# A change to a kernel

A Trainium2 kernel in raw Bass. Each change is traced through the code before it is run; then its result is given, and at the end why.

## The inputs

The reference program's inputs, by name, type and shape:

~~~text
x: float32 [8, 256, 512]
ctx_2048: float32 [8, 256, 512]
g_xattn: float32 [1]
g_ffn: float32 [1]
L0_xattn_time_decay: float32 [512]
L0_xattn_time_first: float32 [512]
L0_ffn_Wg: float32 [512, 4]
L0_ffn_bg: float32 [4]
L0_ffn_W1: float32 [4, 512, 2048]
L0_ffn_W2: float32 [4, 2048, 512]
~~~

## The kernel

This version passes the check below. Parts that the changes do not touch are left out, as marked.

~~~python
from contextlib import ExitStack
import math
import numpy as np
import concourse.bass as bass
from concourse import mybir
P = 128
BATCH, SEQ, D = 8, 256, 512
N = BATCH * SEQ
E, H, TOPK = 4, 2048, 2
CAP = N // E
TT = N // P
CT = D // P
HT = H // P
ST = CAP // P
SPT = SEQ // P
GROUPS = (1, 2, 2, 2, 1)
NG = len(GROUPS)
FIRST = tuple(SPT * sum(GROUPS[:g]) for g in range(NG + 1))
UNITS = NG * CT
UN = 2 * SEQ
RING = 8
SHIFT = 7.5
# ... lines 23 to 29 left out
EPS = 1e-5
# ... lines 31 to 42 left out
C_ID, C_TRI, C_GRP, C_IOTA, C_TOK, C_RESET, C_ONE, C_LANE = 0, 128, 256, 384, 512, 528, 656, 664
C_ALL = C_LANE + ROUNDS
# ... lines 45 to 48 left out
def tiles_of(g):
    return range(FIRST[g], FIRST[g + 1])
def runs(a, b):
    cuts = [a] + [t for t in range(a + 1, b) if t % RING == 0] + [b]
# ... lines 53 to 66 stand in the diff
    g = step // CT - 1
    if g < 0:
        return []
    k = step % CT
    tiles = tiles_of(g)
    return [tiles[k]] if k < len(tiles) else []
def constant_table():
    t = np.zeros((P, C_ALL), np.float32)
    t[:, C_ID:C_ID + P] = np.eye(P)
    t[:, C_TRI:C_TRI + P] = np.triu(np.ones((P, P)), 1)
    t[:, C_GRP:C_GRP + P] = np.kron(np.ones((Q, Q)), np.kron(np.eye(E), np.ones((LANES, LANES))))
    t[:, C_ONE:C_ONE + LANES] = np.tile(np.eye(LANES), (P // LANES, 1))
    t[:, C_IOTA:C_IOTA + P] = np.arange(P)
    t[:, C_TOK:C_TOK + TT] = np.arange(TT)[None] * P + np.arange(P)[:, None]
# ... lines 81 to 84 left out
def program(nc, x, ctx_in, w1, w2, scalars, consts, out):
    xn2_table = nc.dram_tensor("xn2_table", (N, D), F32, kind="Internal").ap()
# ... lines 87 to 94 left out
    with stack:
        def sb(name, shape, dt=F32):
            return stack.enter_context(nc.sbuf_tensor(name, shape, dt))
        def sem(name):
            return stack.enter_context(nc.semaphore(name))
# ... lines 100 to 103 left out
        cst = sb("cst", [P, C_ALL])
        ident = cst[:, C_ID:C_ID + P]
        tri16 = sb("tri16", [P, P], BF16)
        ones16 = sb("ones16", [P, P], BF16)
# ... lines 108 to 116 left out
        eps = sb("eps", [P, 1])
        chan = sb("chan", [P, 7, CT])
        r2_all = sb("r2_all", [P, TT])
# ... lines 120 to 130 left out
        x_sb = rows[:, :].rearrange("p (t d) -> p t d", t=TT)
# ... lines 132 to 144 left out
        num = part(arena, at, (2, UN))
        rden = part(arena, at, (2, UN))
        y_a = part(arena, at, (2, UN))
        x1t = part(arena, at, (2, CT, UN))
        xn2 = part(arena, at, (RING, D))
        state = part(arena, at, (2, 2 * UN + 8))
        lgt = part(arena, at, (UN,))
        burnt = part(arena, at, (2, H // 2), BF16)
# ... lines 153 to 161 left out
        w2_hi = part(arena, at, (HT, D), F16)
        w2_lo = part(arena, at, (HT, D), F16)
        h_hi = part(arena, at, (HT, CAP), F16)
        h_lo = part(arena, at, (HT, CAP), F16)
        tok = part(arena, at, (ST, D))
# ... lines 167 to 169 left out
        y_c = part(arena, at, (2, D))
        assert at[0] <= 23 * 1024
        spent = h_f[:, :, :].rearrange("p a c -> p (a c)").bitcast(BF16).rearrange("p (a c) -> p a c", a=2)
        hot = part(arena, at, (TT, P), F16)
        assert at[0] <= 24 * 1024
        bn1 = sb("bn1", [P, TT, 6])
        mv1 = sb("mv1", [P, TT, 2])
# ... lines 177 to 184 stand in the diff
        bn2 = sb("bn2", [P, TT - EDGE2[NG - 1], 6])
        mv2 = sb("mv2", [P, TT - EDGE2[NG - 1], 2])
        mhalf = sb("mhalf", [P, TT])
        lg = sb("lg", [P, TT, E])
# ... lines 189 to 201 left out
        group16 = sb("group16", [P, P], F16)
# ... lines 203 to 210 left out
        vals = sb("vals", [P, E, TT, 4], F16)
        rest = sb("rest", [P, E, TT])
# ... lines 213 to 231 left out
        s_cst = sem("constants_landed")
# ... lines 233 to 239 left out
        s_x = [sem(f"x_landed_{k}") for k in range(FIRST[2] // 2 + SPT // 2 + NG - 2)]
        s_c0 = [sem(f"ctx_landed_tile_{k}") for k in range(SPT)]
        s_c = [sem(f"ctx_landed_{k}") for k in range(NG + 1)]
        s_x1st = [sem(f"x1_stored_{g}") for g in range(NG)]
        s_xn2st = [sem(f"xn2_stored_{g}") for g in range(NG)]
# ... lines 245 to 247 left out
        setup_d = sem("setup_dve")
        setup_a = sem("setup_act")
        setup_p = sem("setup_pe")
        s_zero = sem("decay_cleared")
        s_decay = sem("decay_ready")
# ... lines 253 to 258 stand in the diff
        s_ek = sem("ek_rows_ready")
        s_m = sem("m_rows_ready")
        s_kv = sem("m_and_ek_transposed")
# ... lines 262 to 265 left out
        s_num = sem("num_ready")
        s_ln = sem("ln_done")
        s_r = sem("rden_ready")
        s_y = sem("y_ready")
        s_x1t = sem("x1t_ready")
# ... lines 271 to 275 left out
        s_neg2 = sem("neg2_done")
        s_sq2 = sem("squares_summed")
        s_bn2 = sem("bn2_done")
# ... lines 279 to 285 stand in the diff
        b_rsum = sem("softmax_sum_ready")
        b_wide = sem("wide_probs_ready")
        b_lanes = sem("lanes_filled")
# ... lines 289 to 337 left out
        def hold(eng, name):
            eng.sem_inc(passed[name], 1)
# ... lines 340 to 342 left out
        def piece_of(t):
            return t if t < SPT else t // 2 + 1 if t < FIRST[2] else FIRST[2] // 2 + group_of(t) - 1
# ... lines 345 to 350 left out
        def length(u):
            return GROUPS[u // CT] * SEQ
# ... lines 353 to 356 left out
        def _(sp):
            def rows_of(v, first, last):
                return v[:, first:last, :]
            for t in range(SPT):
                sp.dma_start(x_sb[:, t:t + 1, :], rows_of(x_v, t, t + 1)).then_inc(s_x[piece_of(t)], 16)
            sp.dma_start(cst[:, 0:C_TRI], consts[:, 0:C_TRI]).then_inc(s_id, 16)
            sp.wait_ge(s_x[piece_of(SPT - 1)], 16)
            for t in range(FIRST[1], FIRST[2], 2):
                sp.dma_start(x_sb[:, t:t + 2, :], rows_of(x_v, t, t + 2)).then_inc(s_x[piece_of(t)], 16)
            a, b = FIRST[1], FIRST[2]
            sp.dma_start(c_sb[:, a:b, :], rows_of(c_v, a, b)).then_inc(s_c[1], 16)
            sp.dma_start(cst[:, C_TRI:], consts[:, C_TRI:]).then_inc(s_cst, 16)
            a, b = FIRST[2], FIRST[3]
            sp.dma_start(x_sb[:, a:b, :], rows_of(x_v, a, b)).then_inc(s_x[piece_of(a)], 16)
            sp.dma_start(c_sb[:, a:RING, :], rows_of(c_v, a, RING)).then_inc(s_c[2], 16)
            for g in range(3, NG):
                a, b = FIRST[g], FIRST[g + 1]
                sp.dma_start(x_sb[:, a:b, :], rows_of(x_v, a, b)).then_inc(s_x[piece_of(a)], 16)
            start(sp, s_w1, s_w2)
            sp.wait_ge(s_m, FIRST[3] - RING)
            sp.dma_start(c_sb[:, 0:FIRST[3] - RING, :], rows_of(c_v, RING, FIRST[3])).then_inc(s_c[3], 16)
            sp.wait_ge(s_m, FIRST[4] - RING)
            sp.dma_start(c_sb[:, FIRST[3] - RING:FIRST[4] - RING, :], rows_of(c_v, FIRST[3], FIRST[4])).then_inc(s_c[4], 16)
            sp.dma_start(w1_raw[:, :, :], w1_v[:, 0]).then_inc(s_w1, 16)
            sp.wait_ge(s_m, FIRST[5] - RING)
            sp.dma_start(c_sb[:, FIRST[4] - RING:FIRST[5] - RING, :], rows_of(c_v, FIRST[4], FIRST[5])).then_inc(s_c[5], 16)
            def store_x1(g):
                a, b = FIRST[g], FIRST[g + 1]
                sp.wait_ge(s_x1, b)
# ... lines 386 to 392 stand in the diff
                for g in groups:
                    sp.wait_ge(s_x1st[g], 16)
                a, b = k * HT // CT, (k + 1) * HT // CT
                sp.dma_start(w2_raw[:, a:b, :], w2_v[:, 0, a:b, :]).then_inc(s_w2q[k], 16)
            for g in range(NG - 2):
# ... lines 398 to 400 left out
            store_x1(NG - 2)
            store_x1(NG - 1)
            first_w2(1, (2,))
            store_xn2(NG - 2)
            store_xn2(NG - 1)
            first_w2(2, (3,))
            first_w2(3, (4,))
            with sp.Fori(1, E) as e:
                sp.wait_ge(c_w1hi, START + e * CT)
                sp.wait_ge(c_w1lo, START + e * CT)
                sp.dma_start(w1_raw[:, :, :], w1_v[:, bass.ds(e, 1)].rearrange("p a k h -> p (a k) h")).then_inc(s_w1, 16)
                sp.wait_ge(c_w2hi, START + e * HT)
                sp.wait_ge(c_w2lo, START + e * HT)
                sp.dma_start(w2_raw[:, :, :], w2_v[:, bass.ds(e, 1)].rearrange("p a t d -> p (a t) d")).then_inc(s_w2, 16)
        @block.tensor
        def _(pe):
            start(pe, b_prefix, c_tokt, c_h, c_y)
            def kv(u):
                g, ct = u // CT, u % CT
                if u >= 2:
                    pe.wait_ge(s_den if GROUPS[g] > 1 else s_num, u - 1)
                for i, t in enumerate(tiles_of(g)):
                    if ct == 0:
                        pe.wait_ge(s_ek, t + 1)
                    nc.tensor.transpose(pair(u, length(u) + i * P, length(u) + (i + 1) * P), ek[:, t % RING, ct * P:(ct + 1) * P], ident)
                if u >= 2:
                    pe.wait_ge(s_num, u - 1)
# ... lines 428 to 432 left out
            def xt(u):
                g, ct = u // CT, u % CT
                if u >= 1:
                    pe.wait_ge(s_x1t, u)
# ... lines 437 to 439 left out
            def residual_rows(t):
                g = group_of(t)
                part_t = slice((t - FIRST[g]) * P, (t - FIRST[g] + 1) * P)
                pe.wait_ge(s_x1t, CT * (g + 1))
                if 2 <= t < FIRST[NG - 1]:
                    pe.wait_ge(s_x1, t - 1)
                for k in range(CT):
                    last = nc.tensor.transpose(ps[:, PR[t], k * P:(k + 1) * P], x1t[:, g % 2, k, part_t], ident)
                last.then_inc(s_row, 1)
            def router(u):
                g, ct, q = u // CT, u % CT, u // CT % (NG - 1)
                cols = slice(0, length(u)) if g < NG - 1 else slice(UN - length(u), UN)
                pe.wait_ge(s_x1t, u + 1)
                if u == 0:
                    pe.wait_ge(setup_d, 6)
                if u == COPY_AT:
                    pe.wait_ge(s_ltc, 1)
                nc.tensor.matmul(ps[32 * q:32 * q + E, PL, cols], wg_c[:, ct, :], x1t[:, g % 2, ct, 0:length(u)],
# ... lines 458 to 467 left out
            pe.wait_ge(setup_d, 2)
            for k in range(CT):
                last = nc.tensor.matmul(ps[:, PL, 0:E], ones32[:, :], wg_raw[:, k, :], start=k == 0, stop=k == CT - 1)
            last.then_inc(setup_p, 1)
# ... lines 472 to 482 stand in the diff
                residual_rows(t)
            router(UNITS - 1)
            router_rows(1)
            def top_everywhere(count, m, bank):
                pe.wait_ge(c_wtop, START + count)
                nc.tensor.transpose(ps[:, bank, 0:P], wtop[:, m:m + 1].to_broadcast([P, P]), ident).then_inc(c_topt, 1)
            for i in range(TT // Q):
                if i % (TT // Q // 2) == 0:
                    pe.wait_ge(b_wide, i // (TT // Q // 2) + 1)
                last = nc.tensor.transpose(ps[:, 0, i * P:(i + 1) * P], prob_x[:, i, :], ident)
            last.then_inc(b_lanes, 1)
# ... lines 494 to 500 stand in the diff
            pe.wait_ge(b_flags, START + 2)
            f = flags[:, :, :, :].rearrange("p a e t -> p (a e t)")
            nc.tensor.matmul(ps[:, PF, 0:2 * E * TT], tri16[:, :], f, start=True, stop=True).then_inc(b_prefix, 1)
            nc.tensor.matmul(ps[:, PG, 0:2 * E * TT], ones16[:, :], f, start=True, stop=True).then_inc(b_prefix, 1)
# ... lines 505 to 509 left out
            def next_list(e):
                for t in range(TT):
                    if t % (TT // 2) == 0:
                        pe.wait_ge(b_hot, e * 2 + t // (TT // 2) + 3)
                    some = put[:, e + 1, t, :] if isinstance(e, int) else \
                        put[:, bass.ds(e + 1, 1), t, :].rearrange("p a c -> p (a c)")
                    last = nc.tensor.matmul(ps[:, PI, 0:ST * 4], hot[:, t, :], some,
# ... lines 517 to 618 left out
        def _(act):
# ... lines 620 to 626 left out
            def first_scale(t):
                act.wait_ge(s_mv1, t + 1)
                nc.scalar.activation(var1[:, t:t + 1], mv1[:, t, 1:2], ACT.Ln, bias=eps[:, :]).then_inc(s_lnv, 1)
                act.wait_ge(s_lnv, t + 1)
                nc.scalar.activation(r1[:, t:t + 1], var1[:, t:t + 1], ACT.Exp, scale=-0.5).then_inc(s_r0, 1)
            def set_decay(k, part):
                act.wait_ge(s_zero, k + 1)
                v = decay[:, k, part * UN:(part + 1) * UN].rearrange("p (b s) -> p b s", s=SEQ)[:, :, 1:SEQ]
                nc.scalar.activation(v, v, ACT.Identity, bias=chan[:, 1, k:k + 1]).then_inc(s_decay, 1)
            def exp_rows(t):
                if t < SPT:
                    act.wait_ge(s_nb0, t + 1)
                    act.wait_ge(s_r0, t + 1)
                else:
                    act.wait_ge(s_nb, 2 * max(g for g in range(len(EDGE1)) if EDGE1[g] <= t))
                if t >= RING:
                    act.wait_ge(s_kv, CT * (group_of(t - RING) + 1))
                nc.scalar.activation(ek[:, t % RING, :], x_sb[:, t, :], ACT.Exp,
                                     bias=nb1[:, t:t + 1], scale=r1[:, t:t + 1]).then_inc(s_ek, 1)
            act.wait_ge(s_eps, 1)
            first_scale(0)
            nc.scalar.activation(chan[:, 0, :], td[:, 0, :], ACT.Exp).then_inc(setup_a, 1)
            exp_rows(0)
            act.wait_ge(setup_a, 2)
            nc.scalar.activation(chan[:, 1, :], chan[:, 0, :], ACT.Exp, scale=-1.0).then_inc(setup_a, 1)
            first_scale(1)
            act.wait_ge(setup_d, 4)
            nc.scalar.activation(chan[:, 3, :], chan[:, 2, :], ACT.Exp, scale=-1.0).then_inc(setup_a, 1)
            nc.scalar.activation(chan[:, 5, :], chan[:, 4, :], ACT.Exp).then_inc(setup_a, 1)
# ... lines 656 to 660 left out
            def take_rows(t):
                act.wait_ge(s_row, t + 1)
                if t >= FIRST[NG - 1]:
                    act.wait_ge(s_bn2, t - EDGE2[NG - 1] + 1)
                nc.scalar.activation(x_sb[:, t, :], ps[:, PR[t], :], ACT.Copy, accum_out=sum2[:, t:t + 1]).then_inc(s_x1, 1)
            def sum_squares(t):
                act.wait_ge(s_x1, t + 1)
                nc.scalar.activation(neg2[:, t:t + 1], sum2[:, t:t + 1], ACT.Copy, scale=-1.0 / D).then_inc(s_neg2, 1)
# ... lines 669 to 674 stand in the diff
                if u >= 2:
                    act.wait_ge(s_y, u - 1)
                nc.scalar.activation(rden[:, u % 2, cols], den[:, u % 2, cols], ACT.Ln,
                                     scale=chan[:, 5, u % CT:u % CT + 1]).then_inc(s_ln, 1)
                act.wait_ge(s_ln, u + 1)
                nc.scalar.activation(rden[:, u % 2, cols], rden[:, u % 2, cols], ACT.Exp, scale=-1.0).then_inc(s_r, 1)
            def router_copy(part):
# ... lines 682 to 689 stand in the diff
                                     scale=1.0 / H, accum_out=wmax[:, 0, j:j + 1]).then_inc(c_w1sum, 1)
            for u in range(UNITS):
                one_over_den(u)
                if u in (2, 3):
                    set_decay(2 * u - CT, 1)
                    set_decay(2 * u - CT + 1, 1)
                for t in ROWS_IN.get(u, ()):
                    exp_rows(t)
# ... lines 698 to 711 stand in the diff
            nc.scalar.activation(pex[:, :, :], pex[:, :, :], ACT.Exp).then_inc(b_exp, 1)
            for j in range(len(SUMS) + 1, 2 * CT):
                w1_half_row(j)
            def w1_high(e):
                act.wait_ge(c_down, START + 2 * e + 1)
                for k in range(CT):
                    nc.scalar.activation(w1_hi[:, k, :], w1_raw[:, k, :], ACT.Copy, scale=down[:, 0:1]).then_inc(c_w1hi, 1)
            def w1_magnitudes(e):
                act.wait_ge(s_w1, START + (e + 1) * 16)
                act.wait_ge(c_hlo, START + e * HT)
                for k in range(CT):
                    act.wait_ge(c_w1sum, START + 2 * CT + (e - 1) * CT + max(k - 1, 0))
                    nc.scalar.activation(spent[:, k % 2, :], w1_raw[:, k, :], ACT.Abs, scale=1.0 / H,
                                         accum_out=wmax[:, 0, k:k + 1]).then_inc(c_w1sum, 1)
            def w2_magnitudes(e, parts=range(CT)):
# ... lines 727 to 729 left out
                for k in parts:
                    if isinstance(e, int) and e == 0:
                        act.wait_ge(s_w2q[k], 16)
                    some = w2_raw[:, k * HT // CT:(k + 1) * HT // CT, :].rearrange("p a b -> p (a b)")
                    act.wait_ge(c_w2sum, START + e * CT + max(k - 1, 0))
                    nc.scalar.activation(spent[:, k % 2, :], some, ACT.Abs, scale=1.0 / (HT * D // CT),
                                         accum_out=wmax[:, 1, k:k + 1]).then_inc(c_w2sum, 1)
# ... lines 737 to 740 left out
            def gelu_and_w2(e):
                act.wait_ge(c_down, START + 2 * e + 2)
                act.wait_ge(c_y, START + e * ST)
                hold(act, "act")
                with act.Fori(0, HT // HB) as g:
                    for q in range(HB):
                        at = g * HB + q
                        nc.scalar.activation(w2_hi[:, bass.ds(at, 1), :].rearrange("p a d -> p (a d)"),
                                             w2_raw[:, bass.ds(at, 1), :].rearrange("p a d -> p (a d)"),
                                             ACT.Copy, scale=down[:, 1:2]).then_inc(c_w2hi, 1)
                        act.wait_ge(c_h, START + e * HT + at + 1)
                        act.wait_ge(c_hlo, START + e * HT + g * HB + q - HB + 1)
# ... lines 753 to 758 stand in the diff
            w1_high(0)
            w2_magnitudes(0, (2, 3))
            for n in range(CT):
# ... lines 762 to 773 left out
        def _(pool):
            start(pool, c_wall)
            nc.gpsimd.memset(mhalf[:, :], -0.5).then_inc(s_mhalf, 1)
            pool.wait_ge(s_mhalf, 1)
            nc.gpsimd.tensor_scalar(var2[:, :], mhalf[:, :], 1.0, None, ALU.add).then_inc(s_mhalf, 1)
# ... lines 779 to 793 stand in the diff
                elif t < RING:
                    pool.wait_ge(s_c[2], 16)
                else:
                    pool.wait_ge(s_c[group_of(t) + 1 if t >= FIRST[3] else 3], 16)
                pool.wait_ge(s_ek, t + 1)
                if t == SPT:
                    pool.wait_ge(s_m, SPT)
                hold(pool, "pool")
                nc.gpsimd.tensor_tensor(mv[:, t % RING, :], ek[:, t % RING, :], c_sb[:, t % RING, :], ALU.mult).then_inc(s_m, 1)
            def quotient(u):
                cols = slice(0, length(u))
                pool.wait_ge(s_r, u + 1)
                pool.wait_ge(s_num, u + 1)
                if u >= 2:
                    pool.wait_ge(s_x1t, u - 1)
# ... lines 809 to 830 stand in the diff
                hold(pool, "pool")
                nc.gpsimd.tensor_scalar(xn2[:, t % RING, :], x_sb[:, t, :], neg2[:, t:t + 1], r2_all[:, t:t + 1],
                                        ALU.add, ALU.mult).then_inc(s_xn2, 1)
# ... lines 834 to 840 stand in the diff
                    m_rows(t)
# ... lines 842 to 850 stand in the diff
                hold(pool, "pool")
                nc.gpsimd.partition_all_reduce(wall[:, m:m + 1], wtop[:, m:m + 1], P, RMAX).then_inc(c_wall, 1)
            def gather(e):
                pool.wait_ge(b_taken, 2 * e + 1)
                hold(pool, "pool")
# ... lines 856 to 859 left out
            def scatter(e, tiles):
                for s in tiles:
                    pool.wait_ge(c_yout, START + e * ST + s + 1)
                    hold(pool, "pool")
                    nc.gpsimd.indirect_dma_start(out_rows, bass.IndirectOffsetOnAxis(ap=idx[:, e, s:s + 1], axis=0),
                                                 y_c[:, s % 2, :], None,
                                                 bounds_check=N - 1, compute_op=ALU.add).then_inc(c_add[s % 2], 16)
# ... lines 867 to 875 stand in the diff
            nc.gpsimd.memset(none[:, :], 0).then_inc(c_zero, 1)
            pool.wait_ge(c_zero, 1)
            nc.gpsimd.indirect_dma_start(tok[:, 0, :], None, xn2_table, bass.IndirectOffsetOnAxis(ap=none[:, 0:1], axis=0),
# ... lines 879 to 881 left out
            nc.gpsimd.partition_all_reduce(wfirst[:, :], r2_all[:, 0:2], P, RMAX).then_inc(c_first, 1)
# ... lines 883 to 894 left out
        def _(dve):
            nc.vector.memset(eps[:, :], EPS).then_inc(s_eps, 1)
            nc.vector.memset(ones32[:, :], 1.0 / D).then_inc(setup_d, 1)
            nc.vector.memset(ps[:, PL, :], 0.0).then_inc(setup_d, 1)
            def moments(t):
                dve.wait_ge(s_x[piece_of(t)], 16)
                nc.vector.bn_stats(bn1[:, t, :], x_sb[:, t, :]).then_inc(s_bn1, 1)
            def gather_moments(t):
                dve.wait_ge(s_bn1, t + 1)
                nc.vector.bn_aggr(mv1[:, t, :], bn1[:, t, :]).then_inc(s_mv1, 1)
# ... lines 905 to 912 stand in the diff
                                             0.0, ALU.mult, ALU.add).then_inc(s_scan, 1)
            def set_starts(u):
                size = 2 * length(u)
                dve.wait_ge(s_scan, u + 1)
                nc.vector.tensor_copy(starts(state[:, u % 2, 0:size], u), starts(pair(u, 0, size), u)).then_inc(s_fix, 1)
            def sums(u):
                n, size, c = u % 2, length(u), chan[:, 3, u % CT:u % CT + 1]
# ... lines 920 to 922 left out
                nc.vector.scalar_tensor_tensor(den[:, n, 0:size], state[:, n, size:2 * size], c, pair(u, size, 2 * size),
                                               ALU.mult, ALU.add).then_inc(s_den, 1)
                if u >= 2:
                    dve.wait_ge(s_y, u - 1)
                nc.vector.scalar_tensor_tensor(num[:, n, 0:size], state[:, n, 0:size], c, pair(u, 0, size),
                                               ALU.mult, ALU.add).then_inc(s_num, 1)
            def residual(u):
                g, ct, size = u // CT, u % CT, length(u)
                dve.wait_ge(s_y, u + 1)
                dve.wait_ge(s_xt, u + 1)
                if g >= 2:
                    dve.wait_ge(s_row, FIRST[g - 1])
                    dve.wait_ge(s_lgu, CT * (g - 1))
                nc.vector.scalar_tensor_tensor(x1t[:, g % 2, ct, 0:size], y_a[:, u % 2, 0:size], chan[:, 6, ct:ct + 1],
                                               ps[:, PX, 0:size], ALU.mult, ALU.add).then_inc(s_x1t, 1)
            def clear_decay(k):
                nc.vector.memset(decay[:, k, :], 0.0).then_inc(s_zero, 1)
            def first_shift(t):
                dve.wait_ge(s_neg0, t + 1)
                dve.wait_ge(s_r0, t + 1)
                nc.vector.tensor_scalar(nb1[:, t:t + 1], r1[:, t:t + 1], neg2[:, t:t + 1], -SHIFT, ALU.mult, ALU.add).then_inc(s_nb0, 1)
            def negated_mean(t):
                dve.wait_ge(s_mv1, t + 1)
                nc.vector.tensor_scalar(neg2[:, t:t + 1], mv1[:, t, 0:1], -1.0, None, ALU.mult).then_inc(s_neg0, 1)
            def first_m_rows(t):
                dve.wait_ge(s_c0[t], 16)
                dve.wait_ge(s_ek, t + 1)
                nc.vector.tensor_tensor(mv[:, t, :], ek[:, t, :], c_sb[:, t, :], ALU.mult).then_inc(s_m, 1)
# ... lines 951 to 956 left out
            nc.vector.tensor_scalar(chan[:, 2, :], td[:, 1, :], U_LEAST, None, ALU.max).then_inc(setup_d, 1)
            dve.wait_ge(setup_d, 3)
            nc.vector.tensor_scalar(chan[:, 4, :], chan[:, 2, :], 0.0, SHIFT, ALU.min, ALU.add).then_inc(setup_d, 1)
# ... lines 960 to 970 left out
            nc.vector.tensor_scalar(chan[:, 6, :], chan[:, 5, :], tgate[:, 0:1], None, ALU.mult).then_inc(setup_d, 1)
            for u in range(UNITS):
                scan(u)
                for t in STATS.get(u, ()):
                    moments(t)
                set_starts(u)
                for t in STATS.get(u, ()):
                    gather_moments(t)
                sums(u)
                if u > 0:
                    residual(u - 1)
                if u == 0:
                    dve.wait_ge(setup_p, 1)
                    nc.vector.tensor_copy(wg_mean[:, :], ps[:, PL, 0:E]).then_inc(setup_p, 1)
# ... lines 985 to 1001 stand in the diff
                ins.then_inc(b_dve, 1)
                dve.wait_ge(b_dve, steps[0])
            def over_experts(ap):
# ... lines 1005 to 1019 stand in the diff
            step(nc.vector.tensor_tensor(lg[:, inner:TT, :], routed[:, 0, edge:CT],
                                         r2_all[:, inner:TT].unsqueeze(2).to_broadcast([P, SPT, E]), ALU.mult))
            step(nc.vector.tensor_tensor(lg[:, :, :], lg[:, :, :], bg_b.unsqueeze(1).to_broadcast([P, TT, E]), ALU.add))
            step(nc.vector.tensor_reduce(lmax[:, :], lg[:, :, :], AX.X, ALU.max))
            nc.vector.tensor_tensor(pex[:, :, :], lg[:, :, :], over_experts(lmax[:, :]), ALU.subtract).then_inc(b_shift, 1)
            mine = lg[:, :, :].unsqueeze(3).to_broadcast([P, TT, E, E])
            theirs = lg[:, :, :].unsqueeze(2).to_broadcast([P, TT, E, E])
            b4 = beats[:, :, :].rearrange("p t (e j) -> p t e j", e=E)
            step(nc.vector.tensor_tensor(b4, theirs, mine, ALU.is_gt))
            for i in range(1, E):
                nc.vector.tensor_tensor(b4[:, :, i, 0:i], lg[:, :, 0:i], lg[:, :, i:i + 1].to_broadcast([P, TT, i]),
# ... lines 1031 to 1033 left out
            step(nc.vector.tensor_reduce(rank[:, :, :], b4, AX.X, ALU.add))
            dve.wait_ge(b_exp, 1)
            step(nc.vector.scalar_tensor_tensor(pex[:, :, :], rank[:, :, :], float(TOPK), pex[:, :, :], ALU.is_lt, ALU.mult))
            step(nc.vector.tensor_reduce(psum_r[:, :], pex[:, :, :], AX.X, ALU.add))
            nc.vector.reciprocal(psum_r[:, :], psum_r[:, :]).then_inc(b_rsum, 1)
            dve.wait_ge(b_rsum, 1)
            for n in range(2):
                half = slice(n * TT // 2, (n + 1) * TT // 2)
                nc.vector.tensor_tensor(prob_x[:, n * TT // Q // 2:(n + 1) * TT // Q // 2, :]
                                        .rearrange("p i (q e l) -> p (i q) e l", q=Q, e=E),
                                        pex[:, half, :].unsqueeze(3).to_broadcast([P, TT // 2, E, LANES]),
                                        psum_r[:, half].unsqueeze(2).unsqueeze(3).to_broadcast([P, TT // 2, E, LANES]),
                                        ALU.mult).then_inc(b_wide, 1)
            prob_e = prob[:, :, :].rearrange("p t e -> p e t")
# ... lines 1048 to 1054 left out
            def bounded_power(count, m):
                dve.wait_ge(c_wpow, START + count)
                nc.vector.tensor_scalar(wpow[:, m:m + 1], wpow[:, m:m + 1], 2.0 ** -100, 0.125, ALU.max, ALU.mult).then_inc(c_wpow2, 1)
# ... lines 1058 to 1061 left out
            def h_scales(n):
                dve.wait_ge(c_wpow2, START + 2 * n + 1)
                nc.vector.tensor_scalar(h_up[:, :], wpow[:, 0:1], H_LESS, None, ALU.mult).then_inc(c_hsc, 1)
                dve.wait_ge(c_hsc, START + 2 * n + 1)
                nc.vector.reciprocal(h_down[:, :], h_up[:, :]).then_inc(c_hsc, 1)
                dve.wait_ge(c_hsc, START + 2 * n + 2)
            def power_scale(count, m):
                power_of(count, m)
                bounded_power(count, m)
# ... lines 1071 to 1100 stand in the diff
                if r == 0:
                    bound = cst[:, C_LANE:C_LANE + 1]
                else:
                    dve.wait_ge(b_cand, r)
                    bound = cand[:, 0:1].bitcast(F32)
                nc.vector.tensor_scalar(scratch, spread, bound, None, ALU.is_ge, ALU.add, accum_out=cnt[:, 0:1]).then_inc(b_cnt, 1)
# ... lines 1107 to 1114 left out
                nc.vector.tensor_scalar(spot[:, :], cst[:, C_ONE:C_ONE + LANES], cnt[:, 0:1], None, ALU.mult).then_inc(b_spot, 1)
                between(r)
                dve.wait_ge(b_lane_n, r + 1)
                nc.vector.tensor_scalar(reached[:, :], ps[:, PC, 0:LANES], float(CAP), None, ALU.is_ge, ALU.add,
                                        accum_out=steps_up[:, 0:1]).then_inc(b_reached, 1)
                dve.wait_ge(b_reached, r + 1)
                nc.vector.tensor_scalar(digit[:, 0:1], steps_up[:, 0:1], -1.0, float(1 << shift(r)), ALU.add, ALU.mult).then_inc(b_digit, 1)
# ... lines 1122 to 1124 left out
                elif r < ROUNDS - 1:
# ... lines 1126 to 1130 left out
            thr_b = ps[:, PW, 0:E * LANES].rearrange("p (e l) -> p e l", e=E)[:, :, 0:1].to_broadcast([P, E, TT])
            nc.vector.tensor_tensor(flags[:, 0], prob_e, thr_b, ALU.is_gt).then_inc(b_flags, 1)
            nc.vector.tensor_tensor(flags[:, 1], prob_e, thr_b, ALU.is_equal).then_inc(b_flags, 1)
# ... lines 1134 to 1161 left out
            def take_list(e):
# ... lines 1163 to 1167 left out
                nc.vector.scalar_tensor_tensor(kept[:, 1, :], kept[:, 0, :], 1.0 / 2048, lists[:, :, 2], ALU.mult, ALU.add).then_inc(b_p, 1)
                dve.wait_ge(b_p, e * 2 + 2)
                nc.vector.scalar_tensor_tensor(plist[:, e, :], kept[:, 1, :], 1.0 / 2048, lists[:, :, 1], ALU.mult, ALU.add).then_inc(b_taken, 1)
# ... lines 1171 to 1176 left out
            def w1_low(e, parts):
                dve.wait_ge(c_w1hi, START + (e + 1) * CT)
                for q in parts:
                    some = slice(q * CAP, (q + 1) * CAP)
                    nc.vector.scalar_tensor_tensor(w1_lo[:, :, some], w1_raw[:, :, some], down[:, 0:1], w1_hi[:, :, some],
                                                   ALU.mult, ALU.subtract).then_inc(c_w1lo, 1)
            def token_low(done, blocks, bank=PT * 2):
                for k in blocks:
                    dve.wait_ge(c_tokhi, START + done * CT + k + 1)
                    nc.vector.tensor_tensor(tok_lo[:, k, :], ps[:, bank[k], :], tok_hi[:, k, :], ALU.subtract).then_inc(c_toklo, 1)
            def halves_of_h_and_w2(e, first, last):
                hold(dve, "dve")
                with dve.Fori(first, last) as g:
                    for q in range(HB):
                        at = g * HB + q
                        one = bass.ds(at, 1)
# ... lines 1193 to 1195 left out
                        nc.vector.scalar_tensor_tensor(row(w2_lo), row(w2_raw), down[:, 1:2], row(w2_hi),
                                                       ALU.mult, ALU.subtract).then_inc(c_w2lo, 1)
                        dve.wait_ge(c_gelu, START + e * HT + at + 1)
                        nc.vector.tensor_scalar(row(h_hi), h_f[:, q, :], h_down[:, 0:1], None, ALU.mult).then_inc(c_hhi, 1)
                        dve.wait_ge(c_hhi, START + e * HT + at + 1)
                        nc.vector.scalar_tensor_tensor(row(h_lo), h_f[:, q, :], h_down[:, 0:1], row(h_hi),
                                                       ALU.mult, ALU.subtract).then_inc(c_hlo, 1)
# ... lines 1203 to 1219 left out
            for n in range(CT):
                dve.wait_ge(c_tokhi, START + n + 1)
                there = half_pair(n)[1]
# ... lines 1223 to 1275 left out
~~~

## The check

Each version is built for the chip and then run in the instruction-level simulator with its race detector on. The run must end, and the outputs must be finite and agree with the reference within bounds. A version can fail by a data race, a semaphore race, a deadlock, NaN or inf, wrong values, a read of memory that it has not written, or a refusal by the build. The simulator fills memory that was never written with NaN and refuses most reads of bytes that still belong to an earlier tile. The race detector takes semaphore waits and drains, with what follows from them, as order. Queue order serves between TensorE's matmuls and transposes, except in the row-tile case below; on another engine it does not order a compute instruction's write after an earlier compute instruction's read, whatever the distance. It also counts as data races, when nothing orders them, two engines on one PSUM bank and 32-partition quadrant, reads included; two matmuls from different row tiles of one tiling mode into one bank and quadrant; and two Pool instructions in which different Q7 cores both read or both write the same 16 partitions, the cores being counted from each operand's start partition. A wait on an engine's compute instruction covers its earlier compute instructions. Most reads of SBUF or PSUM bytes last written under another tensor's name are refused, padding included.

## Change 1, to the kernel above

~~~diff
--- before.py
+++ after.py
@@ -53,14 +53,16 @@
     return list(zip(cuts[:-1], cuts[1:]))
 def group_of(tile):
     return max(g for g in range(NG) if FIRST[g] <= tile)
-STATS = {0: (2, 3), 1: (4, 5), 2: (6, 7), 3: (8, 9), 4: (10, 11), 5: (12, 13), 8: (14,), 9: (15,)}
-EDGE1 = (0, 2, 4, 6, 10, 14, 16)
-SCALES1 = {0: 1, 1: 2, 3: 3, 5: 4, 9: 5}
+STATS = {0: (2, 3), 1: (4, 5), 2: (6, 7), 3: (8, 9), 4: (10, 11)}
+STATS_A = {4: 12, 7: 13, 8: 14, 10: 15}
+FROM_A = min(STATS_A.values())
+EDGE1 = (0, 2, 4, 6, 10, FROM_A, 14, 16)
+SCALES1 = {0: 1, 1: 2, 3: 3, 5: 4, 8: 5, 11: 6}
 ROWS_IN = {0: (2, 3), 1: (4, 5), 3: (6,), 4: (7,), 5: (8, 9), 6: (10,), 7: (11,), 8: (12,), 9: (13,),
            12: (14,), 13: (15,)}
 SCALES2 = {7: 0, 13: 1, 17: 2}
 NORMS2 = {8: (0,), 9: (1,), 14: (2,), 15: (3,), 16: (4,), 17: (5,), 18: (6,), 19: (7,)}
-SUMS = (10, 11, 14, 15)
+SUMS = (11, 14, 15)
 EDGE2 = (0, 2, 6, 10, 13, 16)
 COPY_AT = CT * (NG - 1)
 def rows_out(step):
@@ -177,8 +179,12 @@
         var1 = sb("var1", [P, TT])
         r1 = sb("r1", [P, TT])
         nb1 = sb("nb1", [P, TT])
+        sum1 = sb("sum1", [P, TT - FROM_A])
+        neg1 = sb("neg1", [P, TT - FROM_A])
+        sq1 = sb("sq1", [P, TT - FROM_A])
         sum2 = sb("sum2", [P, TT])
         neg2 = sb("neg2", [P, TT])
+        nb2 = sb("nb2", [P, TT])
         sq2 = sb("sq2", [P, TT])
         var2 = sb("var2", [P, TT])
         square = sb("square", [P, D], BF16)
@@ -253,6 +259,9 @@
         s_mhalf = sem("mhalf_ready")
         s_bn1 = sem("bn1_done")
         s_mv1 = sem("moments1_ready")
+        s_sum1 = sem("sums1_ready")
+        s_neg1 = sem("means1_negated")
+        s_sq1 = sem("squares1_summed")
         s_var1 = sem("var1_done")
         s_r1 = sem("r1_ready")
         s_nb = sem("shift1_ready")
@@ -279,7 +288,11 @@
         s_mv2 = sem("moments2_ready")
         s_var2 = sem("var2_done")
         s_r2 = sem("r2_ready")
+        s_lnv2 = sem("last_logarithms_ready")
+        s_r2last = sem("last_r2_ready")
         s_xn2 = sem("xn2_ready")
+        s_nb2 = sem("last_shifts_ready")
+        s_xn2a = sem("last_xn2_ready")
         b_dve = sem("stage_b_dve")
         b_exp = sem("exp_done")
         b_shift = sem("shifted_ready")
@@ -386,7 +399,9 @@
                 sp.dma_start(out_v[:, a:b, :], x_sb[:, a:b, :]).then_inc(s_x1st[g], 16)
             def store_xn2(g):
                 a, b = FIRST[g], FIRST[g + 1]
-                sp.wait_ge(s_xn2, b)
+                sp.wait_ge(s_xn2, min(b, EDGE2[NG - 2]))
+                if b > EDGE2[NG - 2]:
+                    sp.wait_ge(s_xn2a, b - EDGE2[NG - 2])
                 for i, j in runs(a, b):
                     sp.dma_start(xn2_v[:, i:j, :], xn2[:, i % RING:i % RING + j - i, :]).then_inc(s_xn2st[g], 16)
             def first_w2(k, groups):
@@ -472,11 +487,14 @@
             for u in range(UNITS):
                 if u + 2 < UNITS:
                     kv(u + 2)
+                if u == UNITS - 1:
+                    residual_rows(TT - SPT - 1)
                 xt(u)
                 if u > 0:
                     router(u - 1)
                 for t in rows_out(u):
-                    residual_rows(t)
+                    if u < UNITS - 1:
+                        residual_rows(t)
                 if u == COPY_AT + 2:
                     router_rows(0)
             for t in tiles_of(NG - 1):
@@ -494,7 +512,7 @@
             for r in range(ROUNDS):
                 pe.wait_ge(b_spot, r + 1)
                 nc.tensor.matmul(ps[:, PC, 0:LANES], group16[:, :], spot[:, :], start=True, stop=True).then_inc(b_lane_n, 1)
-                if r == 0:
+                if r == 1:
                     top_everywhere(1, 0, PW)
             pe.wait_ge(b_thr, 1)
             nc.tensor.transpose(ps[:, PW, 0:P], base[:, 0:1].bitcast(F32).to_broadcast([P, P]), ident).then_inc(b_thrall, 1)
@@ -669,6 +687,18 @@
                 act.wait_ge(s_neg2, t + 1)
                 nc.scalar.activation(square[:, :], x_sb[:, t, :], ACT.Square, bias=neg2[:, t:t + 1],
                                      accum_out=sq2[:, t:t + 1]).then_inc(s_sq2, 1)
+            def sums_of_rows(t):
+                i = t - FROM_A
+                one = slice(i, i + 1)
+                act.wait_ge(s_x[piece_of(t)], 16)
+                if i > 0:
+                    act.wait_ge(s_sq1, i)
+                nc.scalar.activation(burnt[:, 0, 0:D], x_sb[:, t, :], ACT.Copy, accum_out=sum1[:, one]).then_inc(s_sum1, 1)
+                act.wait_ge(s_sum1, i + 1)
+                nc.scalar.activation(neg1[:, one], sum1[:, one], ACT.Copy, scale=-1.0 / D).then_inc(s_neg1, 1)
+                act.wait_ge(s_neg1, i + 1)
+                nc.scalar.activation(burnt[:, 0, 0:D], x_sb[:, t, :], ACT.Square, bias=neg1[:, one],
+                                     accum_out=sq1[:, one]).then_inc(s_sq1, 1)
             def one_over_den(u):
                 cols = slice(0, length(u))
                 act.wait_ge(s_den, u + 1)
@@ -682,8 +712,19 @@
                 act.wait_ge(s_lgu, COPY_AT if part == 0 else UNITS)
                 some = slice(part * UN // 2, (part + 1) * UN // 2)
                 nc.scalar.copy(lgt[:, some], ps[:, PL, some]).then_inc(s_ltc, 1)
+            def last_roots():
+                summed, stated = slice(EDGE2[NG - 2], EDGE2[NG - 1]), slice(EDGE2[NG - 1], TT)
+                some = slice(EDGE2[NG - 2], TT)
+                act.wait_ge(s_sq2, EDGE2[NG - 1])
+                nc.scalar.activation(var2[:, summed], sq2[:, summed], ACT.Ln, bias=eps[:, :], scale=1.0 / D).then_inc(s_lnv2, 1)
+                act.wait_ge(s_mv2, TT - EDGE2[NG - 1])
+                nc.scalar.activation(var2[:, stated], mv2[:, :, 1], ACT.Ln, bias=eps[:, :]).then_inc(s_lnv2, 1)
+                act.wait_ge(s_lnv2, 2)
+                nc.scalar.activation(r2_all[:, some], var2[:, some], ACT.Exp, scale=-0.5).then_inc(s_r2last, 1)
             def w1_half_row(j):
                 act.wait_ge(s_w1, START + 16)
+                if j == 0:
+                    act.wait_ge(s_sq1, TT - FROM_A)
                 if j >= 2:
                     act.wait_ge(c_w1sum, START + j - 1)
                 nc.scalar.activation(burnt[:, j % 2, :], w1_raw[:, j // 2, j % 2 * (H // 2):(j % 2 + 1) * (H // 2)], ACT.Abs,
@@ -698,14 +739,20 @@
                 if u > 0:
                     for t in rows_out(u - 1):
                         take_rows(t)
-                        sum_squares(t)
+                        if u < UNITS - 2:
+                            sum_squares(t)
+                if u in STATS_A:
+                    sums_of_rows(STATS_A[u])
                 if u in SUMS:
                     w1_half_row(SUMS.index(u))
                 if u == COPY_AT:
                     router_copy(0)
             take_rows(TT - 3)
+            sum_squares(TT - 5)
+            sum_squares(TT - 4)
+            router_copy(1)
+            last_roots()
             take_rows(TT - 2)
-            router_copy(1)
             take_rows(TT - 1)
             w1_half_row(len(SUMS))
             act.wait_ge(b_shift, 1)
@@ -753,6 +800,14 @@
                         nc.scalar.activation(h_f[:, q, :], ps[:, PH[q], :], ACT.Gelu,
                                              scale=up[:, 0:1]).then_inc(c_gelu, 1)
             nc.scalar.preload_act_table(ACT.Gelu)
+            def last_norm2(t):
+                g = group_of(t - RING)
+                act.wait_ge(s_xn2st[g], 16 * len(runs(FIRST[g], FIRST[g + 1])))
+                act.wait_ge(s_nb2, 1)
+                nc.scalar.activation(xn2[:, t % RING, :], x_sb[:, t, :], ACT.Identity, bias=nb2[:, t:t + 1],
+                                     scale=r2_all[:, t:t + 1]).then_inc(s_xn2a, 1)
+            for t in range(EDGE2[NG - 2], TT):
+                last_norm2(t)
             act.wait_ge(s_kv, UNITS)
             act.wait_ge(s_m, TT)
             w2_magnitudes(0, (0, 1))
@@ -779,15 +834,24 @@
             pool.wait_ge(s_mhalf, 2)
             def scales1(g):
                 some = slice(EDGE1[g], EDGE1[g + 1])
-                pool.wait_ge(s_mv1, EDGE1[g + 1])
-                hold(pool, "pool")
-                nc.gpsimd.tensor_scalar(var1[:, some], mv1[:, some, 1], EPS, None, ALU.add).then_inc(s_var1, 1)
+                by_act = EDGE1[g] >= FROM_A
+                there = slice(EDGE1[g] - FROM_A, EDGE1[g + 1] - FROM_A)
+                if by_act:
+                    pool.wait_ge(s_sq1, EDGE1[g + 1] - FROM_A)
+                    hold(pool, "pool")
+                    nc.gpsimd.tensor_scalar(var1[:, some], sq1[:, there], 1.0 / D, EPS, ALU.mult, ALU.add).then_inc(s_var1, 1)
+                else:
+                    pool.wait_ge(s_mv1, EDGE1[g + 1])
+                    hold(pool, "pool")
+                    nc.gpsimd.tensor_scalar(var1[:, some], mv1[:, some, 1], EPS, None, ALU.add).then_inc(s_var1, 1)
                 pool.wait_ge(s_var1, g)
                 nc.gpsimd.tensor_tensor(r1[:, some], var1[:, some], mhalf[:, some], ALU.pow).then_inc(s_r1, 1)
                 pool.wait_ge(s_r1, g)
-                nc.gpsimd.tensor_tensor(nb1[:, some], mv1[:, some, 0], r1[:, some], ALU.mult).then_inc(s_nb, 1)
+                mean = neg1[:, there] if by_act else mv1[:, some, 0]
+                nc.gpsimd.tensor_tensor(nb1[:, some], mean, r1[:, some], ALU.mult).then_inc(s_nb, 1)
                 pool.wait_ge(s_nb, 2 * g - 1)
-                nc.gpsimd.tensor_scalar(nb1[:, some], nb1[:, some], -1.0, -SHIFT, ALU.mult, ALU.add).then_inc(s_nb, 1)
+                nc.gpsimd.tensor_scalar(nb1[:, some], nb1[:, some], 1.0 if by_act else -1.0, -SHIFT,
+                                        ALU.mult, ALU.add).then_inc(s_nb, 1)
             def m_rows(t):
                 if t < FIRST[2]:
                     pool.wait_ge(s_c[1], 16)
@@ -809,22 +873,21 @@
                 nc.gpsimd.tensor_tensor(y_a[:, u % 2, cols], num[:, u % 2, cols], rden[:, u % 2, cols], ALU.mult).then_inc(s_y, 1)
             def scales2(g):
                 some = slice(EDGE2[g], EDGE2[g + 1])
-                if g < NG - 1:
-                    pool.wait_ge(s_sq2, EDGE2[g + 1])
-                    hold(pool, "pool")
-                    nc.gpsimd.tensor_scalar(var2[:, some], sq2[:, some], 1.0 / D, EPS, ALU.mult, ALU.add).then_inc(s_var2, 1)
-                else:
-                    pool.wait_ge(s_mv2, EDGE2[g + 1] - EDGE2[g])
-                    hold(pool, "pool")
-                    nc.gpsimd.tensor_scalar(var2[:, some], mv2[:, :, 1], EPS, None, ALU.add).then_inc(s_var2, 1)
+                pool.wait_ge(s_sq2, EDGE2[g + 1])
+                hold(pool, "pool")
+                nc.gpsimd.tensor_scalar(var2[:, some], sq2[:, some], 1.0 / D, EPS, ALU.mult, ALU.add).then_inc(s_var2, 1)
                 pool.wait_ge(s_var2, g + 1)
                 nc.gpsimd.tensor_tensor(r2_all[:, some], var2[:, some], mhalf[:, some], ALU.pow).then_inc(s_r2, 1)
-                if g == NG - 1:
-                    nc.gpsimd.tensor_scalar(neg2[:, some], mv2[:, :, 0], -1.0, None, ALU.mult).then_inc(s_neg2, 1)
+            def last_means():
+                pool.wait_ge(s_mv2, TT - EDGE2[NG - 1])
+                hold(pool, "pool")
+                nc.gpsimd.tensor_scalar(neg2[:, EDGE2[NG - 1]:TT], mv2[:, :, 0], -1.0, None, ALU.mult).then_inc(s_neg2, 1)
+                some = slice(EDGE2[NG - 2], TT)
+                pool.wait_ge(s_neg2, EDGE2[NG - 1] + 1)
+                pool.wait_ge(s_r2last, 1)
+                nc.gpsimd.tensor_tensor(nb2[:, some], neg2[:, some], r2_all[:, some], ALU.mult).then_inc(s_nb2, 1)
             def norm2(t):
                 pool.wait_ge(s_r2, max(g for g in range(NG) if EDGE2[g] <= t) + 1)
-                if t >= EDGE2[NG - 1]:
-                    pool.wait_ge(s_neg2, EDGE2[NG - 1] + 1)
                 if t >= RING:
                     g = group_of(t - RING)
                     pool.wait_ge(s_xn2st[g], 16 * len(runs(FIRST[g], FIRST[g + 1])))
@@ -834,7 +897,8 @@
             for u in range(UNITS):
                 if u in SCALES1:
                     scales1(SCALES1[u])
-                quotient(u)
+                if u < UNITS - 1:
+                    quotient(u)
                 if u in SCALES2:
                     scales2(SCALES2[u])
                 for t in ROWS_IN.get(u, ()):
@@ -842,9 +906,8 @@
                 for t in NORMS2.get(u, ()):
                     norm2(t)
             norm2(8)
-            scales2(NG - 2)
             norm2(9)
-            scales2(NG - 1)
+            last_means()
             def share_top(count, m):
                 pool.wait_ge(c_wtop, START + count)
                 pool.wait_ge(c_wpow, START + count - 1)
@@ -867,9 +930,6 @@
             def added(e):
                 for n in range(2):
                     pool.wait_ge(c_add[n], (e + 1) * 16 * ST // 2)
-            pool.wait_ge(b_wide, 2)
-            for t in range(10, TT):
-                norm2(t)
             for g in range(NG):
                 pool.wait_ge(s_xn2st[g], 16 * len(runs(FIRST[g], FIRST[g + 1])))
                 pool.wait_ge(s_x1st[g], 16)
@@ -905,8 +965,8 @@
             def scan(u):
                 size = 2 * length(u)
                 dve.wait_ge(s_kv, u + 1)
-                if u < CT or u == CT:
-                    dve.wait_ge(s_decay, u + 1 if u < CT else 2 * CT)
+                if u < 2 * CT:
+                    dve.wait_ge(s_decay, u + 1)
                 if u >= 2:
                     dve.wait_ge(s_num, u - 1)
                 nc.vector.tensor_tensor_scan(state[:, u % 2, 1:size + 1], decay[:, u % CT, 0:size], pair(u, 0, size),
@@ -985,17 +1045,38 @@
                     dve.wait_ge(setup_p, 2)
                     nc.vector.tensor_tensor(wg_c[:, :, :], wg_raw[:, :, :], wg_mean[:, :].unsqueeze(1).to_broadcast([P, CT, E]),
                                             ALU.subtract).then_inc(setup_d, 1)
-            residual(UNITS - 1)
-            for i, t in enumerate(range(EDGE2[NG - 1], TT)):
+            def last_quotient():
+                u = UNITS - 1
+                dve.wait_ge(s_r, u + 1)
+                dve.wait_ge(s_num, u + 1)
+                dve.wait_ge(s_x1t, u - 1)
+                some = slice(0, length(u))
+                nc.vector.tensor_tensor(y_a[:, u % 2, some], num[:, u % 2, some], rden[:, u % 2, some], ALU.mult).then_inc(s_y, 1)
+            def last_stats(t):
+                i = t - EDGE2[NG - 1]
                 if t < FIRST[NG - 1]:
                     dve.wait_ge(s_x1, t + 1)
                     nc.vector.bn_stats(bn2[:, i, :], x_sb[:, t, :]).then_inc(s_bn2, 1)
                 else:
                     dve.wait_ge(s_row, t + 1)
                     nc.vector.bn_stats(bn2[:, i, :], ps[:, PR[t], :]).then_inc(s_bn2, 1)
-            for i in range(TT - EDGE2[NG - 1]):
+            def last_moments(t):
+                i = t - EDGE2[NG - 1]
                 dve.wait_ge(s_bn2, i + 1)
                 nc.vector.bn_aggr(mv2[:, i, :], bn2[:, i, :]).then_inc(s_mv2, 1)
+            nc.vector.memset(ones16[:, :], 1.0).then_inc(setup_d, 1)
+            dve.wait_ge(s_cst, 16)
+            nc.vector.tensor_copy(tri16[:, :], cst[:, C_TRI:C_TRI + P]).then_inc(setup_d, 1)
+            nc.vector.tensor_copy(group16[:, :], cst[:, C_GRP:C_GRP + P]).then_inc(setup_d, 1)
+            nc.vector.tensor_copy(vals[:, :, :, 0], cst[:, C_TOK:C_TOK + TT].unsqueeze(1).to_broadcast([P, E, TT]))
+            last_quotient()
+            residual(UNITS - 1)
+            last_stats(TT - 3)
+            last_stats(TT - 2)
+            last_moments(TT - 3)
+            last_stats(TT - 1)
+            last_moments(TT - 2)
+            last_moments(TT - 1)
             steps = [0]
             def step(ins, of=1):
                 steps[0] += of
@@ -1005,15 +1086,12 @@
                 return ap.unsqueeze(2).to_broadcast([P, TT, E])
             routed = ps[:, PT_L, :].rearrange("p (b q r) -> p q b r", b=CT, q=NG - 1)[:, :, :, 0:E]
             inner, edge = TT - SPT, CT - SPT
-            nc.vector.memset(ones16[:, :], 1.0).then_inc(setup_d, 1)
-            dve.wait_ge(s_cst, 16)
-            nc.vector.tensor_copy(tri16[:, :], cst[:, C_TRI:C_TRI + P]).then_inc(setup_d, 1)
-            nc.vector.tensor_copy(group16[:, :], cst[:, C_GRP:C_GRP + P]).then_inc(setup_d, 1)
             dve.wait_ge(s_ltt, 2)
             dve.wait_ge(s_r2, 1)
             step(nc.vector.tensor_tensor(lg[:, 0:SPT, :], routed[:, 0, 0:SPT],
                                          r2_all[:, 0:SPT].unsqueeze(2).to_broadcast([P, SPT, E]), ALU.mult))
-            dve.wait_ge(s_r2, NG)
+            dve.wait_ge(s_r2, NG - 2)
+            dve.wait_ge(s_r2last, 1)
             step(nc.vector.tensor_tensor(lg[:, SPT:inner, :].rearrange("p (q b) e -> p q b e", b=CT), routed[:, 1:NG - 1],
                                          r2_all[:, SPT:inner].rearrange("p (q b) -> p q b", b=CT).unsqueeze(3)
                                          .to_broadcast([P, NG - 2, CT, E]), ALU.mult))
@@ -1071,30 +1149,31 @@
                 scales_of(count, m)
                 dve.wait_ge(c_down, START + count)
             def between(r):
-                if r == 0:
+                if r == 1:
                     dve.wait_ge(c_w1sum, START + 2 * CT)
                     nc.vector.tensor_reduce(wtop[:, 0:1], wmax[:, 0, :], AX.X, ALU.max).then_inc(c_wtop, 1)
-                elif r == 1:
+                elif r == 2:
                     widest(1, 0, PW)
-                elif r == 2:
+                elif r == 3:
                     power_of(1, 0)
-                elif r == 3:
+                elif r == 4:
                     bounded_power(1, 0)
-                elif r == 4:
+                elif r == 5:
                     scales_of(1, 0)
-                elif r == 5:
+                elif r == 0:
+                    step(nc.vector.tensor_tensor(rest[:, :, :], prob_e, vals[:, :, :, 1], ALU.subtract))
+                elif r == 6:
+                    step(nc.vector.tensor_scalar(rest[:, :, :], rest[:, :, :], 2048.0, None, ALU.mult))
+                elif r == 7:
                     step(nc.vector.tensor_copy(vals[:, :, :, 2], rest[:, :, :]))
-                elif r == 6:
+                elif r == 8:
                     step(nc.vector.tensor_tensor(rest[:, :, :], rest[:, :, :], vals[:, :, :, 2], ALU.subtract))
-                elif r == 7:
+                elif r == 9:
                     step(nc.vector.tensor_scalar(vals[:, :, :, 3], rest[:, :, :], 2048.0, None, ALU.mult))
             def lane(r):
                 return cst[:, C_LANE + r:C_LANE + r + 1].bitcast(I32)
-            nc.vector.tensor_copy(vals[:, :, :, 0], cst[:, C_TOK:C_TOK + TT].unsqueeze(1).to_broadcast([P, E, TT]))
             step(nc.vector.tensor_tensor(prob[:, :, :], pex[:, :, :], over_experts(psum_r[:, :]), ALU.mult))
             step(nc.vector.tensor_copy(vals[:, :, :, 1], prob_e))
-            step(nc.vector.tensor_tensor(rest[:, :, :], prob_e, vals[:, :, :, 1], ALU.subtract))
-            step(nc.vector.tensor_scalar(rest[:, :, :], rest[:, :, :], 2048.0, None, ALU.mult))
             dve.wait_ge(b_lanes, 1)
             spread = ps[:, 0, :]
             for r in range(ROUNDS):
~~~

### Trace

1. Hunks in order, with GROUPS=(1,2,2,2,1), FIRST=(0,2,6,10,14,16), NG=5, CT=4, UNITS=20, EDGE2=(0,2,6,10,13,16):
 - Tables: STATS loses tiles 12 to 15, STATS_A={4:12,7:13,8:14,10:15}, FROM_A=12, EDGE1=(0,2,4,6,10,12,14,16), new SCALES1, SUMS of three.
 - New small SBUF tensors sum1, neg1, sq1, nb2; new semaphores s_sum1, s_neg1, s_sq1, s_lnv2, s_r2last, s_nb2, s_xn2a.
 - SP: store_xn2 waits s_xn2 up to 10, then s_xn2a.
 - PE: residual_rows(13) moves ahead of xt(19); top_everywhere moves to round 1.
 - ACT: sums_of_rows, last_roots, last_norm2 added; sum_squares(11) and (12) move after take_rows(13).
 - Pool: scales1 gets an ACT branch; scales2(3), scales2(4), quotient(19) and norm2(10..15) go; last_means added.
 - DVE: s_decay wait per unit; last_quotient; statistics reordered; setup copies earlier; between(r) renumbered to 9.

2. First-norm statistics by ACT. sums_of_rows(12) has i=0 and writes sum1, neg1, sq1 column 0, with s_sum1 and s_neg1 waits between. Pool scales1(5) at u=8 waits `s_sq1, EDGE1[6]-FROM_A` = 2. Those come at ACT u=4 and u=7, before ACT's exp_rows(12) at u=8, which waits s_nb >= 10. Pool runs scales1(5) ahead of quotient(8), so no cycle forms. scales1(6) at u=11 needs s_sq1 >= 4, from u=8 and u=10; exp_rows(14) is at u=12. The shift is neg1*r1*1.0-SHIFT, the right sign.

3. Scratch burnt[:,0,0:D]. Is it overwritten unordered? Each trip i>0 waits `s_sq1, i`, the Square follows s_neg1, and w1_half_row(0) at u=11 waits `s_sq1, TT - FROM_A` = 4. SUMS now supplies j=0..2, then `w1_half_row(len(SUMS))` is j=3, then j=4..7: eight increments, matching 2*CT.

4. s_decay. ACT's set_decay at u=2 and u=3 adds four increments in order k=0..3 after the first four, so scan(4) waiting for 5 gets part 1 of k=0, and scan(7) waits for 8.

5. PE at u=19: `residual_rows(TT - SPT - 1)` is tile 13, which equals rows_out(19). It waits s_x1t >= 16 (residual(15), DVE loop u=16) and s_x1 >= 12 (take_rows(11), ACT loop u=18). Both are reachable. Then xt(19), router(18), residual_rows(14) and (15), which wait only s_x1t >= 20: the s_x1 wait is guarded by `2 <= t < FIRST[NG - 1]`, which is 14.

6. last_quotient on DVE increments s_y as number 20. Could it overtake Pool's 19th and meet `s_y, u + 1` early? DVE runs residual(18) first, which waits s_y >= 19, so all of Pool's increments have landed. It also waits s_r >= 20, s_num >= 20 and s_x1t >= 18. Closed by residual(18).

7. s_neg2 now. ACT increments it 13 times, in sum_squares(0..12); Pool adds one in last_means. sum_squares reads `act.wait_ge(s_neg2, t + 1)`, which means "my own column t is written" only if Pool's increment cannot already be in the count.
 Pool's increment follows `pool.wait_ge(s_mv2, TT - EDGE2[NG - 1])` = 3. What stands behind s_mv2 = 3? DVE last_stats(13) waits s_x1 >= 14, which is take_rows(13) on ACT. last_stats(14) and (15) wait s_row 15 and 16, from PE, behind residual(19).
 Earlier Pool waits (norm2(9): s_r2 >= 3, hence s_sq2 >= 10; quotient(18): s_r >= 19, which ACT gives after sum_squares(10)) reach only tile 10.

8. ACT's order before the change: in the loop, each take_rows(t) was followed by sum_squares(t), so sum_squares(12) at u=19 came before take_rows(13). An s_x1 count of 14 then covered every ACT increment of s_neg2.
 After: u=18 and u=19 skip sum_squares (`if u < UNITS - 2`), and the tail is take_rows(13), sum_squares(11), sum_squares(12). An s_x1 count of 14 covers s_neg2 only up to 11 increments (tiles 0..10).

9. So Pool's increment is unordered with sum_squares(11) and (12). At `act.wait_ge(s_neg2, 12)` the value 12 can be eleven from ACT plus Pool's one. The wait can pass before neg2[:,11] is written, and the Square then reads it as its bias. The same holds at 13 for tile 12.
 Is there a closing line? take_rows(13) and one_over_den(19) are the last ACT work that DVE and PE need before s_mv2 reaches 3; last_means' waits on s_neg2 >= 14 and s_r2last come after its own increment. `hold` only increments a semaphore. No printed line orders it. Timing may favour ACT (DVE must do three statistics first), but timing is not order. The Bass page lists same-engine waits as often required, and the Trainium skill on ScalarE's queue gives FIFO issue, not visibility of a written [P,1] operand, so this wait is needed.

10. Remaining places. last_roots: s_sq2 >= 13 is ACT's own; s_mv2 >= 3 needs s_x1 14, already issued, and PE's tiles 14 and 15, which do not wait on ACT's later take_rows. No deadlock. take_rows(14) waits s_bn2 >= 2, so the ACT and DVE reads of bank PR[14] stay ordered.
 last_norm2(10..15): waits s_xn2st of groups 1 and 2 (32 for runs(6,10)) and s_nb2, which covers s_r2last. store_xn2(3) waits s_xn2 >= 10 and s_xn2a >= 4; store_xn2(4) waits 6. Counts agree.
 DVE waits s_r2 >= 3 and s_r2last >= 1 before the remaining logits; scales2 runs for g=0,1,2, so 3 is reached.

11. between(r): prob_e minus vals[...,1] runs at r=0 and the last vals write at r=9. ROUNDS is on a left-out line; it must be at least 10. LANES is 8 (C_ONE to C_LANE), three bits a round, so ten rounds is plausible. top_everywhere at r=1 waits c_wtop, set in between(1), which DVE issues before its b_lane_n wait. The moved copies of tri16, group16 and vals column 0 still follow s_cst.

12. Weighing: most counts close. The one opening is s_neg2, incremented by Pool after s_mv2 while ACT still waits on values 12 and 13 that this increment can supply. It holds on every schedule as a missing order, so the race detector should report it as a semaphore race; a data race on neg2 columns 11 and 12 is its consequence. The forecast is a failure by semaphore race.

Verdict before the run: it fails with a semaphore race (chance of passing: 17 in 100).

### Result

The version failed with a semaphore race.

~~~text
SemaphoreRace: Pool (I-3530) increments semaphore 170:neg2_done from 13 to 14 and is not ordered after Activation (I-2932)'s wait for it >= 12, which can be met by Activation (I-2930) (incremented it to 12) and also by this update: on hardware the wait may pass after either.
~~~

## Trying a fix

Step 9 found it: Pool's I-3530 in `last_means` takes `s_neg2` to 14 unordered after Activation's wait for 12, in `sum_squares(11)`. A wait for `s_sq2` at `EDGE2[NG - 1]`, 13, supplies both missing orders: Square 12 follows the waits for 12 and 13.

~~~diff
--- before.py
+++ after.py
@@ -880,4 +880,5 @@
                 nc.gpsimd.tensor_tensor(r2_all[:, some], var2[:, some], mhalf[:, some], ALU.pow).then_inc(s_r2, 1)
             def last_means():
+                pool.wait_ge(s_sq2, EDGE2[NG - 1])
                 pool.wait_ge(s_mv2, TT - EDGE2[NG - 1])
                 hold(pool, "pool")
~~~

Count 13 of `s_sq2` comes only from `sum_squares(12)`, so Pool's increment then follows both endangered waits. That instruction needs nothing from `last_means`, and ACT's first wait on Pool's result, `s_nb2`, stands later in `last_norm2`; no cycle forms. The other counts, `s_y` and `s_xn2a` included, close. Left to fear are a second fault behind the first, likely in left-out bank or arena lines, or a round count below ten. Chance of passing: 85 in 100.

The patched version passed the check.

The run confirms that the wait for `s_sq2` at 13 supplies the missing order and closes no cycle; the patched version was not run on a chip. It cures the fault, and no second fault showed, so the fear about left-out lines, a guess, did not come true. The patch gives up an overlap: Pool's negation for tiles 13 to 15 can no longer run beside `sum_squares(11)` and `sum_squares(12)`. The same wait placed after the one on `s_mv2` would serve too.

## Why change 1 failed

The deciding rule is the race detector's: an increment that a wait did not count, but that could help to meet it, must be ordered after that wait, or after the increments that the wait counted.

The starting kernel had two guards. `sum_squares(12)` preceded `take_rows(13)`, and Pool ran `scales2(NG - 2)`, with its wait for `s_sq2` at 13, before its increment. On a chip an early enough Pool increment could let Square read a stale bias; whether it could come that early was not tested.

The trace in hindsight. The forecast before the first run was right. Steps 7 to 9 decided it, and they hold.

Step 8 names one of the two lost guards; it leaves out that the removed `scales2(NG - 2)` made Pool wait for `s_sq2` at 13, the wait that the patched version puts back.

The pass of the patched version bears out steps 10 and 11 on deadlock and counts, for the simulator. Step 11's ten rounds rested on the left-out `ROUNDS` and on a guess of three bits a round. The consequence in step 12, a data race on columns 11 and 12, was not reported.

To carry over. When a change delays an engine's work past the point another engine waits on, or drops a wait such as `s_sq2` at 13, list every semaphore that more than one engine increments. Check that each increment that could help to meet a wait without being counted by it is ordered after that wait, or after the increments that the wait counts.
